# A change to a kernel

A Trainium2 kernel in raw Bass. Each change is traced through the code before it is run; then its result is given, and at the end why.

## The inputs

From the reference program:

~~~python
kernel_name = 'mk_cond_resid_d4_seqx_r4_1ca3c1'
~~~

The reference program's inputs, by name, type and shape:

~~~text
x: float32 [32, 64, 1024]
itok_B_0_15: int32 [32]
itok_B_2_6: int32 [32]
itok_B_78_3631: int32 [32]
itok_B_0_31: int32 [32]
L0_cond_weights: float32 [16, 64, 64]
L1_cond_W_gate: float32 [2752, 1024]
L1_cond_W_up: float32 [2752, 1024]
L1_cond_W_down: float32 [1024, 2752]
L1_cond_A_gate: float32 [1, 16, 16, 1024]
L1_cond_B_gate: float32 [1, 16, 2752, 16]
L1_cond_A_up: float32 [1, 16, 16, 1024]
L1_cond_B_up: float32 [1, 16, 2752, 16]
L1_cond_A_down: float32 [1, 16, 16, 2752]
L1_cond_B_down: float32 [1, 16, 1024, 16]
L2_cond_log_dt: float32 [64]
L2_cond_C: float32 [64, 64, 2]
L2_cond_log_A_real: float32 [64, 64]
L2_cond_A_imag: float32 [64, 64]
L2_cond_D: float32 [64]
L3_cond_weights: float32 [32, 64, 64]
L3_cond_biases: float32 [32, 1, 64]
~~~

## The kernel

This version passes the check below. Parts that the changes do not touch are left out, as marked.

~~~python
from contextlib import ExitStack
import concourse.bass as bass
import numpy as np
from concourse import mybir
ALU = mybir.AluOpType
ACT = mybir.ActivationFunctionType
F32 = mybir.dt.float32
F32R = mybir.dt.float32r
I32 = mybir.dt.int32
P = 128
B, C, T = 32, 64, 1024
F, RANK = 2752, 16
NCOND, NLORA, NSUBJ = 16, 16, 32
NST = 64
NCH = 4
CB = B // NCH
TOK = CB * C
KB = T // P
PAIRS = B // 2
CP = CB // 2
# ... lines 21 to 23 left out
GU = 2 * FULL + 1
D0 = 12
HB = CB // 2
HT = TOK // 2
AD0_U, REST_U, AD1_U, DOWN0A_U, AD2_U, DOWN0B_U = range(2 + 2 * FULL, 8 + 2 * FULL)
AD_UNITS = {AD0_U: (0, 8), AD1_U: (8, 15), AD2_U: (15, FB)}
# ... lines 30 to 32 left out
assert REST * 2 == P and HB * RANK * 2 == P and DOWN1_U % 2 == 0 and TOK == 512
LS = 32
KROW = T + P
TRING, URING = 4, 4
ROUND = 1.5 * 2.0 ** 23
LN2_HI, LN2_LO = 0.693359375, -2.12194440e-4
CONSTS_WBD, CONSTS = 3, 14
TAIL = FULL // 2 + 1
KG_TH, KG_U, KG_V, KG_UE, KG_VE = 23, 32, 36, 37, 38
KG_UV, KG_K = 73, 75
KA_ALL = 9
TWO_PI = 6.283185
def build(nc, x, cond, lora, length, subj, w0, wgu, wd, agu, ad, bgu, bd, log_dt, c_ri, log_ar, a_im,
          d_skip, w3, bias, out):
    ctx = ExitStack()
    with ctx:
        def sem(name):
            return ctx.enter_context(nc.semaphore(name))
        def dram(name, shape):
            return nc.dram_tensor(name, shape, F32).ap()
        agu_of = dram("agu_of_batches", (NCH, P, CB * 2 * KB * RANK))
        ad_of = dram("ad_of_batches", (NCH, P, CB, FB * RANK))
        bgu_of = dram("bgu_of_batches", (NCH, HB * RANK, GU + 1, 2, P))
        bd_of = dram("bd_of_batches", (NCH, HB * RANK, KB, 2, P))
        x1_dram = dram("x1_dram", (NCH, P, KB, TOK))
        k_dram = dram("k_dram", (C, KROW))
        base = (nc.sbuf_base + 63) // 64 * 64
        def place(at, items):
            tiles = []
            for name, shape, dt in items:
                tiles.append(nc.alloc_sbuf_tensor_at(name, shape, dt, offset=at))
                at += (int(np.prod(shape[1:])) * 4 + 63) // 64 * 64
            assert at <= nc.sbuf_usable_end, (at, nc.sbuf_usable_end)
            return tiles, at
        (ids, ident, wbd, mask4, len_i, len_f, mask, bcol, ug), at = place(base, [
            ("ids", [1, 4, B], I32), ("ident", [P, P], F32), ("wbd", [P, PAIRS, P], F32),
            ("mask4", [P, HB], F32),
            ("len_i", [P, B], I32), ("len_f", [P, B], F32),
            ("mask", [P, KB, B], F32), ("bcol", [P, PAIRS], F32), ("ug", [P, URING, KB, B], F32)])
        (jj, ph, e_last, dd, kzero), at = place(at, [
            ("jj", [P, LS], F32), ("ph", [P, 1], F32), ("e_last", [LS, 1], F32), ("dd", [LS, C], F32),
            ("kzero", [C, P], F32)])
# ... lines 75 to 78 left out
        (x1out, spare), at = place(x1out_base, [
            ("x1out", [P, 2, TOK], F32), ("spare", [P, KB - 5, TOK], F32)])
        (xlo, xhi), raw_base = place(at, [("xlo", [P, KB, TOK], F32R), ("xhi", [P, KB, TOK], F32R)])
        (x1s,), end = place(stage_base, [("x1s", [P, NCH, KB, TOK], F32)])
# ... lines 83 to 87 left out
        (act_hi, act_lo), at = place(act_base, [
            ("act_hi", [P, FB, TOK], F32R), ("act_lo", [P, FULL, TOK], F32R)])
        small = "aim cre cim adt w1 w2 adt32 wc tmp th s1 c1 sh em er ei n2 qr qi cr ci al be".split()
        (uu, ux, *sm), at = place(act_base + TAIL * TOK * 4, [
            ("uu", [P, C, LS], F32), ("ux", [P, C, LS], F32)] + [("s4_" + n, [P, C], F32) for n in small])
        assert at <= act_base + FB * TOK * 4
        s = dict(zip(small, sm))
        (vv, ue, ex_x, ex_k, ex_r, ex_p, ex_t, ex_i), at = place(act_base + (FB + TAIL) * TOK * 4, [
            ("vv", [P, C, LS], F32), ("ue", [P, C, LS], F32)] + [
            (n, [P, 2, C], I32 if n == "ex_i" else F32) for n in "ex_x ex_k ex_r ex_p ex_t ex_i".split()])
        assert at <= act_base + (FB + FULL) * TOK * 4
# ... lines 99 to 107 stand in the diff
        ids_in = sem("ids_in")
        par_in = sem("par_in")
# ... lines 110 to 118 stand in the diff
        ka = sem("kernel_step_act")
        kp = sem("kernel_step_pe")
        kzero_ready = sem("kzero_ready")
        k_stored = sem("k_stored")
        silu_table = sem("silu_table")
        x_in = [sem(f"x_in{q}") for q in range(CP)]
        l0_done = sem("l0_done")
        l0_hi = sem("l0_hi")
        l0_lo = sem("l0_lo")
# ... lines 128 to 137 left out
        res_step = sem("res_step")
        x1_ready = sem("x1_ready")
        x1_stored = [sem(f"x1_stored{i}") for i in range(2)]
        mask_ready = sem("mask_ready")
        w3_in = sem("w3_in")
        w3_ready = sem("w3_ready")
        x1_in = sem("x1_in")
        toep_in = [sem(f"toep_in{i}") for i in range(TRING)]
        ug_ready = sem("ug_ready")
        toep_ready = sem("toep_ready")
        conv_done = sem("conv_done")
# ... lines 149 to 157 stand in the diff
        def nth(c, u):
            return c * US + (u // 2 + 1)
        xr = x.rearrange("(c q p) t -> c p q t", c=NCH, q=CP)
        outr = out.rearrange("(n p) t -> n p t", p=P)
        def split_views(u):
            i = u % 2
            if u < 2:
                r = raw[:, i, 0:KB, :].rearrange("p a b -> p (a b)").rearrange(
                    "p (b g k r) -> p g b k r", b=HB, g=2, r=RANK)
                v = [t[:, i, 0:KB, :].rearrange("p k (g b r) -> p g b k r", g=2, r=RANK) for t in (whi, wlo)]
                return [(r[:, g], v[0][:, g], v[1][:, g]) for g in range(2)]
            if u in AD_UNITS:
                k0, k1 = AD_UNITS[u]
                n = k1 - k0
# ... lines 172 to 178 left out
        def _(sp):
            def load_x(c):
                for q in range(CP):
                    if not (isinstance(c, int) and c == 0):
                        sp.wait_ge(l0_done, (c - 1) * CP + q + 1)
                    sp.dma_start(xn[:, q, :], xr[c, :, q, :]).then_inc(x_in[q], 16)
            def load_unit(c, u, parts):
                i = u % 2
                sp.wait_ge(lo_done[i], nth(c, u))
                for dst, src in parts:
                    sp.dma_start(dst, src).then_inc(raw_in[i], 16)
            def flat(i, a, b):
                return raw[:, i, :, :].rearrange("p a b -> p (a b)")[:, a:b]
            def load_b(i, k, of, block):
                n = of.shape[1] if block is None else 2
                src = of if block is None else of[:, bass.ds(block, 1), :, :].rearrange("p o f m -> p (o f) m")
                for rows in (slice(0, 64), slice(64, P)):
                    sp.dma_start(raw[rows, i, k:k + n, :], src).then_inc(raw_in[i], 16)
# ... lines 197 to 212 stand in the diff
                    sp.wait_ge(bgu_in, CB * 16)
                with sp.Fori(0, FULL) as f:
                    for g in range(2):
                        sp.wait_ge(lo_done[g], nth(c, 2) + f)
                        sp.dma_start(raw[:, g, 0:KB, :], wgu[2 * f + g]).then_inc(raw_in[g], 16)
                        load_b(g, KB, bgu_of[c], 2 * f + g)
                def load_a_down(u):
                    k0, k1 = AD_UNITS[u]
                    w = (k1 - k0) * RANK
                    dst = flat(u % 2, 0, CB * w).rearrange("p (b w) -> p b w", w=w)
                    load_unit(c, u, [(dst[:, a:b, :], ad_of[c, :, a:b, k0 * RANK:k1 * RANK])
                                     for a, b in ((0, 3), (3, 6), (6, CB))])
                def load_down_a(i, lb):
                    for k in range(0, D0, D0 // 3):
                        sp.dma_start(raw[:, i, k:k + D0 // 3, :],
                                     wd[lb, :, k:k + D0 // 3, :]).then_inc(raw_in[i], 16)
                def load_down_b(i, lb):
                    sp.dma_start(raw[:, i, 0:FB - D0, :], wd[lb, :, D0:FB, :]).then_inc(raw_in[i], 16)
                    load_b(i, FB - D0, bd_of[c], lb)
                if first:
                    sp.wait_ge(gathered, CB * 2 * 16)
# ... lines 234 to 245 left out
                else:
                    sp.wait_ge(l0_done, NCH * CP)
                    for i in range(2):
                        sp.wait_ge(x1_stored[i], 16 + 16 * (NCH - 1) * KB // 2)
                    sp.dma_start(x1s[:, 0, :, :], x1_dram[0]).then_inc(x1_in, 16)
                def load_down(lb):
                    for i, load in enumerate((load_down_a, load_down_b)):
                        sp.wait_ge(lo_done[i], nth(c, DOWN1_U) + lb - 1)
# ... lines 254 to 258 left out
                for lb in (1, 2):
                    load_down(lb)
                sp.wait_ge(t_ready, 1 + NCH * 5)
                sp.wait_ge(act_done, 1 + NCH * FB)
                sp.dma_start(x1s[:, 1, :, :], x1_dram[1]).then_inc(x1_in, 16)
                with sp.Fori(3, KB) as lb:
                    load_down(lb)
            for row, src in enumerate((cond, lora, subj)):
                sp.dma_start(ids[0:1, row, :], src).then_inc(ids_in, 16)
            load_x(0)
            gather_a_0()
            chunk(0, True, False)
            with sp.Fori(1, NCH - 1) as c:
# ... lines 272 to 278 stand in the diff
                sp.dma_start(rtoep[:, j, :], kt[h]).then_inc(toep_in[j], 16)
            load_x1(0, KB - 2)
            load_x1(KB - 2, KB - 1)
            sp.wait_ge(k_stored, 32)
            for i in range(2):
                sp.wait_ge(lo_done[i], 1 + NCH * US)
# ... lines 285 to 287 left out
            sp.wait_ge(unit_done[1], 1 + NCH * US)
            for j in range(RAW_TILES, TRING):
                load_toep(j, j)
            with sp.Fori(1, C // TRING) as g:
                for j in range(TRING):
# ... lines 293 to 299 stand in the diff
        @block.gpsimd
        def _(pool):
            made = [0]
            def const(ins):
                ins.then_inc(consts, 1)
                made[0] += 1
                pool.wait_ge(consts, made[0])
# ... lines 307 to 309 left out
            const(pool.memset(wbd[:, :, :], 0.0))
            const(pool.memset(ident[:, :], 0.0))
            select(ident[:, :], ALU.not_equal, 1.0, 0, [[-1, P]], 1)
            assert made[0] == CONSTS_WBD
            wv = wbd[:, :, :].rearrange("p n (g d) -> p n g d", g=2)
            def gather_w(n, g, key_row, table, landed):
                k = pool.value_load(ids[0:1, key_row, bass.ds(2 * n + g, 1)], min_val=0,
                                    max_val=table.shape[0] - 1)
                pool.dma_start(wv[64 * g:64 * g + 64, bass.ds(n, 1), g, :],
                               table[bass.ds(k, 1)].rearrange("o c d -> c o d")).then_inc(landed, 16)
                return k
            def add_identity(n0, n1):
                w = wbd[:, n0:n1, :]
                return pool.tensor_tensor(w, w, ident[:, :].unsqueeze(1).to_broadcast([P, n1 - n0, P]), ALU.add)
            def gather_b_gate_up(c, half, b, k, landed):
                pool.dma_start(bgu_of[c, bass.ds(b * RANK, RANK), :, half, :], bgu[k]).then_inc(landed, 16)
            def lora_key(c, half, b):
                return pool.value_load(ids[0:1, 1, bass.ds(c * CB + b + half * HB, 1)], min_val=0,
                                       max_val=NLORA - 1)
            def gather_lora(c, half, b, gate_up, down):
                k = lora_key(c, half, b)
                wa = 2 * KB * RANK
                rows = bass.ds(b * RANK, RANK)
                if gate_up:
                    pool.dma_start(agu_of[c, :, bass.ds((b + half * HB) * wa, wa)],
                                   agu[k]).then_inc(gathered, 16)
                    gather_b_gate_up(c, half, b, k, gathered)
                if down:
                    pool.dma_start(ad_of[c, :, b + half * HB, :], ad[k]).then_inc(gathered, 16)
                    pool.dma_start(bd_of[c, rows, :, half, :], bd[k]).then_inc(gathered, 16)
            pool.wait_ge(ids_in, 48)
            with pool.Fori(0, CP) as n:
                gather_w(n, 0, 0, w0, w0_in)
            for m in (mask4[0:64, :], mask4[64:P, :]):
# ... lines 344 to 359 stand in the diff
            const(pool.memset(ph[C:P, :], 0.0))
            const(pool.memset(e_last[:, :], 0.0))
            select(e_last[:, :], ALU.not_equal, 1.0, 1 - LS, [[0, 1]], 1)
            assert made[0] == CONSTS
            pool.memset(kzero[:, :], 0.0).then_inc(kzero_ready, 1)
            with pool.Fori(CP, PAIRS) as n:
                for g in range(2):
                    gather_w(n, g, 0, w0, w0_in)
            pool.wait_ge(w0_in, 16 * (B - CP))
            add_identity(CP, PAIRS).then_inc(w0_ready, 1)
            for half in range(2):
                with pool.Fori(0, HB) as b:
                    gather_lora(0, half, b, False, True)
            pool.wait_ge(gathered, CB * 2 * 16)
            pool.wait_ge(kzero_ready, 1)
            pool.dma_start(k_dram[:, T:KROW], kzero[:, :]).then_inc(k_stored, 16)
            pool.wait_ge(kg, KG_K)
            pool.dma_start(k_dram[:, 0:T].rearrange("h (a j) -> a h j", j=LS),
                           ksb[:, :, :]).then_inc(k_stored, 16)
            with pool.Fori(1, NCH) as c:
                for half in range(2):
                    with pool.Fori(0, HB) as b:
                        gather_lora(c, half, b, True, True)
                pool.wait_ge(gathered, (c * CB * 4 + CB * 2) * 16)
            pool.iota(mask[:, :, :], pattern=[[P, KB], [0, B]], base=0, channel_multiplier=1,
                      allow_small_or_imprecise_dtypes=True).then_inc(mask_ready, 1)
            pool.wait_ge(l0_done, NCH * CP)
            with pool.Fori(0, PAIRS) as n:
                for g in range(2):
                    k = gather_w(n, g, 2, w3, w3_in)
                    pool.dma_start(bcol[64 * g:64 * g + 64, bass.ds(n, 1)],
                                   bias[bass.ds(k, 1), :].rearrange("o d -> d o")).then_inc(w3_in, 16)
            pool.wait_ge(w3_in, 2 * 16 * B)
            add_identity(0, PAIRS).then_inc(w3_ready, 1)
            pool.wait_ge(x1_in, 16 * 5)
            pool.wait_ge(x1_ready, CREDIT_X1 + NCH * KB)
            x1h = x1s[:, :, :, :].rearrange("p c l (b h) -> p l c b h", h=C)
            with pool.Fori(0, C // URING) as g:
                for j in range(URING):
# ... lines 399 to 404 stand in the diff
            act.wait_ge(consts, 1)
            for b in range(1, CB, 2):
# ... lines 407 to 425 stand in the diff
                fn(ux[:, :, :], ux[:, :, :], ACT.Sin, TWO_PI)
            def sines_of_step():
                act.wait_ge(kg, KG_TH)
# ... lines 429 to 441 left out
            def hi(c, u):
                i = u % 2
                n = nth(c, u)
                act.wait_ge(raw_in[i], n * 48)
                act.wait_ge(unit_done[i], n)
                for r, w_hi, _ in split_views(u):
                    ins = act.activation(w_hi, r, ACT.Copy)
                ins.then_inc(hi_done[i], 1)
            act.activation(silu[0:1, 0:1], ids[0:1, 0, 0:1].bitcast(F32), ACT.Silu).then_inc(silu_table, 1)
            act.wait_ge(silu_table, 1)
            def chunk(c, first, last):
                act.wait_ge(x1_ready, c * KB + CREDIT_X1)
                for q in range(CP):
                    act.wait_ge(l0_done, c * CP + q + 1)
                    b = L0B + 2 * (q % 2)
                    act.activation(xhi[:, :, q * P:(q + 1) * P],
                                   ps[:, b:b + 2, :].rearrange("p b (k m) -> p (b k) m", m=P),
                                   ACT.Copy).then_inc(l0_hi, 1)
                if first:
                    hi(c, 0)
                hi(c, 1)
                if not first:
                    act.dma_start(x1_dram[bass.ds(c - 1, 1), :, KB - 1, :].rearrange("o p t -> (o p) t"),
                                  x1out[:, 1, :]).then_inc(x1_stored[1], 16)
                def width_block(f, after_gate=None, after_up=None):
                    for g, more in ((0, after_gate), (1, after_up)):
                        act.wait_ge(raw_in[g], (nth(c, 2) + f) * 48)
                        act.wait_ge(unit_done[g], nth(c, 2) + f)
                        act.activation(whi[:, g, 0:KB + 2, :], raw[:, g, 0:KB + 2, :],
                                       ACT.Copy).then_inc(hi_done[g], 1)
# ... lines 472 to 475 left out
                    act.activation(silu[:, :], ps[:, GATE, :], ACT.Silu).then_inc(silu_done, 1)
                if first:
# ... lines 478 to 488 left out
                act.activation(silu[0:REST, :], ps[0:REST, GATE, :], ACT.Silu).then_inc(silu_done, 1)
                hi(c, AD2_U)
                hi(c, DOWN0B_U)
                def store(lb, par):
                    if last:
                        return
                    act.wait_ge(x1_ready, c * KB + lb + (1 + CREDIT_X1))
                    act.dma_start(x1_dram[c, :, lb, :], x1out[:, par, :]).then_inc(x1_stored[par], 16)
                with act.Fori(0, KB // 2 - 1) as h:
                    for par in range(2):
                        for i in range(2):
# ... lines 500 to 502 left out
                            act.activation(whi[:, i, :, :], raw[:, i, :, :], ACT.Copy).then_inc(hi_done[i], 1)
                        store(h * 2 + par, par)
                hi(c, UNITS - 2)
                hi(c, UNITS - 1)
                store(KB - 2, 0)
                if not last:
                    hi(c + 1, 0)
            chunk(0, True, False)
            with act.Fori(1, NCH - 1) as c:
                chunk(c, False, False)
            chunk(NCH - 1, False, True)
            act.wait_ge(unit_done[1], 1 + NCH * US)
            with act.Fori(0, C // TRING) as g:
                for j in range(TRING):
# ... lines 517 to 529 stand in the diff
                for k in range(first, first + nblk):
                    for n, (wt, r) in enumerate(((whi, r_hi), (whi, r_lo), (wlo, r_hi))):
                        ins = pe.matmul(bank, wt[:, w, k, :], r(k), start=start and k == first and n == 0,
                                        stop=stop and k == first + nblk - 1 and n == 2)
                return ins
            def s4d_kernel():
                pe.wait_ge(kg, KG_UV)
                per_bank = 512 // LS
                for h in range(C):
                    hb = h % per_bank
                    ins = pe.matmul(ps[0:LS, 4 + h // per_bank, hb * LS:(hb + 1) * LS], uu[:, h, :],
                                    vv[:, h, :], start=True, stop=True)
                ins.then_inc(kp, 1)
            def chunk(c, first):
                pe.wait_ge(w0_ready, 1 if first else 2)
                for q in range(CP):
                    pe.wait_ge(x_in[q], c * 16 + 16)
                    if q >= 2:
                        pe.wait_ge(l0_lo, c * CP + q - 1)
                    b = L0B + 2 * (q % 2)
                    for k in range(KB):
                        ins = pe.matmul(ps[:, b + k // 4, (k % 4) * P:(k % 4) * P + P],
                                        xn[:, q, k * P:(k + 1) * P],
                                        wbd[:, bass.ds(c * CP + q, 1), :].rearrange("p o d -> p (o d)"),
                                        start=True, stop=True)
                    ins.then_inc(l0_done, 1)
                pe.wait_ge(x1_ready, c * KB + CREDIT_X1)
                for u in range(2):
                    pe.wait_ge(l0_lo, c * CP + 2 * u + 2)
                    pe.wait_ge(lo_done[u], nth(c, u) + 1)
                    t0 = u * TOK // 2
                    products(ps[:, DOWN + u, 0:TOK // 2], u, KB, lambda k: xhi[:, k, t0:t0 + TOK // 2],
                             lambda k: xlo[:, k, t0:t0 + TOK // 2], True, True).then_inc(unit_done[u], 1)
                def x_hi(k):
                    return xhi[:, k, :]
                def x_lo(k):
                    return xlo[:, k, :]
                def lora_b(bank, w, k, g, stop=True):
                    for half in range(2):
                        for n, wt in enumerate((whi, wlo)):
                            ins = pe.matmul(bank[:, half * HT:half * HT + HT], wt[:, w, k + half, :],
                                            t_hl[:, g, half, :], start=False, stop=stop and half == 1 and n == 1)
                    return ins
                def width_block(f):
# ... lines 574 to 577 left out
                    lora_b(ps[:, GATE, :], 0, KB, 0).then_inc(unit_done[0], 1)
# ... lines 579 to 581 left out
                    lora_b(ps[:, UP, :], 1, KB, 1).then_inc(unit_done[1], 1)
# ... lines 583 to 588 left out
                def a_down(u):
                    k0, k1 = AD_UNITS[u]
                    pe.wait_ge(act_done, c * FB + k1 + 1)
                    pe.wait_ge(lo_done[u % 2], nth(c, u) + 1)
                    for k in range(k0, k1):
                        for half in range(2):
                            w = (whi, wlo)[half][:, u % 2, k - k0, :]
                            cols = slice(half * HT, half * HT + HT)
                            ins = pe.matmul(ps[:, TDB + half, 0:HT], w, act_hi[:, k, cols], start=k == 0,
                                            stop=k == FULL)
                            if k < FULL:
                                ins = pe.matmul(ps[0:P // 2, TDB + half, 0:HT], w[:, 0:P // 2],
                                                act_lo[:, k, cols], start=False, stop=False)
                    ins.then_inc(unit_done[u % 2], 1)
                def rests():
# ... lines 604 to 608 left out
                    lora_b(ps[:, GATE, :], i, KB + 2, 1).then_inc(unit_done[i], 1)
                def down_a(i, par, lb, n):
                    pe.wait_ge(x1_ready, c * KB + lb + (CREDIT_X1 - 1))
# ... lines 612 to 639 left out
            with pe.Fori(0, C // TRING) as g:
                for j in range(TRING):
# ... lines 642 to 645 left out
                    y = ps[:, j % 2, 0:KB * B]
                    u = ug[:, j % URING, :, :].rearrange("p l b -> p (l b)")
                    for d in range(KB):
                        ins = pe.matmul(y[:, d * B:], toep[:, j, d * P:(d + 1) * P], u[:, 0:(KB - d) * B],
                                        start=d == 0, stop=d == KB - 1)
                    ins.then_inc(conv_done, 1)
            pe.wait_ge(x2_done, C + CREDIT_Y)
# ... lines 653 to 674 stand in the diff
                dve.sem_inc(lo_done[i], 1)
                dve.sem_inc(unit_done[i], 1)
                dve.sem_inc(x1_stored[i], 16)
            dve.sem_inc(silu_done, 1)
# ... lines 679 to 682 left out
            dve.sem_inc(x1_ready, CREDIT_X1)
# ... lines 684 to 687 left out
            def did(ins):
                ins.then_inc(kg, 1)
                step[0] += 1
            def after(n=None):
                dve.wait_ge(kg, step[0] if n is None else n)
            def per_h(t):
                return t[:, :].unsqueeze(2).to_broadcast([P, C, LS])
            powers = jj[:, :].unsqueeze(1).to_broadcast([P, C, LS])
# ... lines 696 to 703 stand in the diff
                did(ts(te, ke, ROUND, -ROUND, ALU.add, ALU.add))
                after()
                did(ts(ke, te, -126.0, 127.0, ALU.max, ALU.min))
                after()
                did(stt(re_, ke, -LN2_HI, xe, ALU.mult, ALU.add))
                after()
                did(stt(re_, ke, -LN2_LO, re_, ALU.mult, ALU.add))
                did(ts(te, ke, 127.0, 2.0 ** 23, ALU.add, ALU.mult))
                after()
                did(dve.tensor_copy(ex_i[:, :, :], te))
                did(ts(pe_, re_, 1 / 5040, None, ALU.mult))
# ... lines 715 to 754 left out
            def v_angles():
                did(tt(vv[:, :, :], per_h(s["w1"]), powers, ALU.mult))
                after()
                did(ts(vv[:, :, :], vv[:, :, :], ph[:, 0:1], None, ALU.add))
                after()
                did(ts(ve[:, :, :], vv[:, :, :], ROUND, -ROUND, ALU.add, ALU.add))
                after()
            def v_angles_to_turns_and_u_exponents():
                did(tt(vv[:, :, :], vv[:, :, :], ve[:, :, :], ALU.subtract))
                assert step[0] == KG_V, step
                after()
                did(tt(ue[:, :, :], per_h(s["adt32"]), powers, ALU.mult))
                assert step[0] == KG_UE, step
            def v_exponents():
# ... lines 769 to 775 stand in the diff
                did(tt(a("sh"), a("sh"), a("sh"), ALU.mult))
                did(tt(a("n2"), a("ea"), a("ea"), ALU.mult))
                did(tt(a("cr"), a("aim"), a("aim"), ALU.mult))
                after()
                did(dve.reciprocal(a("tmp"), a("tmp")))
                did(tt(a("n2"), a("n2"), a("cr"), ALU.add))
# ... lines 782 to 786 left out
                did(stt(a("ei"), a("em"), 1.0, a("s1"), ALU.add, ALU.mult))
# ... lines 788 to 835 left out
            def f32(t):
                return t.bitcast(F32)
            def lo(c, u):
                i = u % 2
                dve.wait_ge(hi_done[i], nth(c, u))
                for r, w_hi, w_lo in split_views(u):
                    ins = tt(w_lo, r, f32(w_hi), ALU.subtract)
                ins.then_inc(lo_done[i], 1)
            TS0 = 0
            TSC = 10
            def lora_t_gate_up(c, u):
# ... lines 847 to 849 left out
                tt(t32[:, cols].rearrange("p (b n) -> p b n", n=C),
                   ps[:, DOWN + u, 0:HT].rearrange("p (b n) -> p b n", n=C),
                   mask4[:, :].unsqueeze(2).to_broadcast([P, HB, C]), ALU.mult).then_inc(t_step, 1)
# ... lines 853 to 856 left out
                for g in range(2):
                    mine, other = slice(64 * g, 64 * g + 64), slice(64 - 64 * g, P - 64 * g)
                    dve.wait_ge(t_step, n + 2 + g)
                    tt(t_hl[other, g, u, :], t32[mine, cols], f32(t_hl[mine, g, u, :]),
                       ALU.subtract).then_inc(t_ready, 1)
            def lora_t_down(c):
# ... lines 863 to 866 left out
                dve.tensor_copy(halves, ps[64:P, TDB:TDB + 2, 0:HT]).then_inc(t_step, 1)
                dve.wait_ge(t_step, n + 1)
                tt(halves, halves, ps[0:64, TDB:TDB + 2, 0:HT], ALU.add).then_inc(t_step, 1)
# ... lines 870 to 876 left out
                tt(t_hl[64:P, 0, :, :], halves, f32(t_hl[0:64, 0, :, :]), ALU.subtract).then_inc(t_ready, 1)
            full = slice(0, P)
            def gate_up(c, f, rows, up):
# ... lines 880 to 882 left out
                tt(act32[rows, :], silu[rows, :], up, ALU.mult).then_inc(mul_done, 1)
                dve.wait_ge(mul_done, n + 2)
                if rows == full:
                    a_hi, a_lo = (t[:, bass.ds(f, 1), :].rearrange("p o t -> p (o t)") for t in (act_hi, act_lo))
                else:
                    a_hi, a_lo = act_hi[rows, FULL, :], act_hi[REST:P, FULL, :]
                dve.tensor_copy(a_hi, act32[rows, :]).then_inc(act_hi_done, 1)
                dve.wait_ge(act_hi_done, n + 1)
                tt(a_lo, act32[rows, :], f32(a_hi), ALU.subtract).then_inc(act_done, 1)
# ... lines 892 to 906 stand in the diff
                    b = L0B + 2 * (q % 2)
                    sl = slice(q * P, (q + 1) * P)
                    tt(xlo[:, :, sl], ps[:, b:b + 2, :].rearrange("p b (k m) -> p (b k) m", m=P),
                       f32(xhi[:, :, sl]), ALU.subtract).then_inc(l0_lo, 1)
                if first:
                    lo(c, 0)
                lo(c, 1)
                if first:
                    dve.wait_ge(consts, CONSTS)
                lo(c, 2)
                for u in range(2):
                    dve.wait_ge(unit_done[u], nth(c, u) + 1)
                    lora_t_gate_up(c, u)
                lo(c, 3)
                if first:
                    step_exponents_and_angles()
                def width_block(f):
                    for g in range(2):
                        dve.wait_ge(hi_done[g], nth(c, 2) + f)
                        tt(wlo[:, g, 0:KB + 2, :], raw[:, g, 0:KB + 2, :], f32(whi[:, g, 0:KB + 2, :]),
                           ALU.subtract).then_inc(lo_done[g], 1)
# ... lines 928 to 939 left out
                with dve.Fori(TAIL + 1 if first else 1, FULL) as f:
                    width_block(f)
                lo(c, AD0_U)
                dve.wait_ge(unit_done[1], nth(c, REST_U - 2) + 1)
                gate_up(c, FULL - 1, full, ps[:, UP, :])
                lo(c, REST_U)
                lo(c, AD1_U)
                lo(c, DOWN0A_U)
                gate_up(c, FULL, slice(0, REST), ps[REST:P, GATE, :])
                lo(c, AD2_U)
                lo(c, DOWN0B_U)
                dve.wait_ge(unit_done[0], nth(c, AD2_U) + 1)
# ... lines 952 to 957 stand in the diff
                        for i in range(2):
                            dve.wait_ge(hi_done[i], nth(c, DOWN1_U) + lb)
                            tt(wlo[:, i, :, :], raw[:, i, :, :], f32(whi[:, i, :, :]),
# ... lines 961 to 968 stand in the diff
                residual(c, KB - 1, 1, last)
            chunk(0, True, False)
            with dve.Fori(1, NCH - 1) as c:
                chunk(c, False, False)
            dve.tensor_copy(len_f[:, :], len_i[:, :]).then_inc(mask_ready, 1)
            dve.wait_ge(mask_ready, 2)
            tt(mask[:, :, :], mask[:, :, :], len_f[:, :].unsqueeze(1).to_broadcast([P, KB, B]),
               ALU.is_lt).then_inc(mask_ready, 1)
            chunk(NCH - 1, False, True)
            dve.wait_ge(mask_ready, 3)
            dve.wait_ge(x1_in, 16 * 5)
            x1h = x1s[:, :, :, :].rearrange("p c l (b h) -> p l c b h", h=C)
            with dve.Fori(0, C // 2) as g:
                for j in range(2):
# ... lines 983 to 985 left out
                    tt(yv[:, j, :, :], ps[:, j, 0:KB * B].rearrange("p (l b) -> p l b", b=B), mask[:, :, :],
                       ALU.mult).then_inc(y_done, 1)
                    dve.wait_ge(y_done, h + (1 + CREDIT_Y))
# ... lines 989 to 1002 stand in the diff
           L2_cond_D, L3_cond_weights, L3_cond_biases):
    import concourse.bacc as bacc
    from concourse.bass_utils import run_bass_kernel_spmd
    n = np.asarray
    cut = FULL * P
    def gate_up_blocks(gate, up, axis_rows):
        g, u = gate[:, :cut].reshape(-1, FULL, P), up[:, :cut].reshape(-1, FULL, P)
        return np.stack([g, u], 2).reshape(-1, 2 * FULL, P)
    wg, wu = n(L1_cond_W_gate).T, n(L1_cond_W_up).T
    w = np.concatenate([gate_up_blocks(wg, wu, T), np.concatenate([wg[:, cut:], wu[:, cut:]], 1)[:, None]], 1)
    wgu = w.reshape(KB, P, GU, P).transpose(2, 1, 0, 3)
    bg = n(L1_cond_B_gate)[0].transpose(0, 2, 1).reshape(NLORA * RANK, F)
    bu = n(L1_cond_B_up)[0].transpose(0, 2, 1).reshape(NLORA * RANK, F)
    zero = np.zeros((NLORA * RANK, REST), np.float32)
    bgu = np.concatenate([gate_up_blocks(bg, bu, 0).reshape(NLORA * RANK, -1), bg[:, cut:], zero, zero,
                          bu[:, cut:]], 1).reshape(NLORA, RANK, GU + 1, P)
    a = np.stack([n(L1_cond_A_gate)[0], n(L1_cond_A_up)[0]], 1)
    agu = a.reshape(NLORA, 2, RANK, KB, P).transpose(0, 4, 1, 3, 2).reshape(NLORA, P, -1)
# ... lines 1021 to 1043 left out
~~~

## The check

Each version is built for the chip and then run in the instruction-level simulator with its race detector on. The run must end, and the outputs must be finite and agree with the reference within bounds. A version can fail by a data race, a semaphore race, a deadlock, NaN or inf, wrong values, a read of memory that it has not written, or a refusal by the build. The simulator fills memory that was never written with NaN and refuses most reads of bytes that still belong to an earlier tile.

## Change 1, to the kernel above

~~~diff
--- before.py
+++ after.py
@@ -99,9 +99,10 @@
         s |= {"dt_": ex_x[:, 0, :], "ea": ex_x[:, 1, :]}
         (ve,), _ = place(x1out_base, [("ve", [P, C, LS], F32)])
         (ksb,), _ = place(x1out_base, [("ksb", [LS, C, LS], F32)])
-        (rtoep, toep, yv, x2n, ostage), _ = place(raw_base, [
+        (rtoep, toep, yv, x2hi, x2lo, ostage, w3hi, w3lo), _ = place(raw_base, [
             ("rtoep", [P, TRING, T], F32), ("toep", [P, TRING, T], F32), ("yv", [P, 2, KB, B], F32),
-            ("x2n", [P, 2, T], F32), ("ostage", [P, 2, T], F32)])
+            ("x2hi", [P, 2, T], F32R), ("x2lo", [P, 2, T], F32R), ("ostage", [P, 2, T], F32),
+            ("w3hi", [P, PAIRS, P], F32R), ("w3lo", [P, PAIRS, P], F32R)])
         RAW_TILES = 2 * 12 * P // T
         ps = ctx.enter_context(nc.psum_tensor("ps", [P, 8, 512], F32))
         GATE, UP, DOWN, TDB, L0B = 0, 1, 2, 6, 4
@@ -110,9 +111,8 @@
         consts = sem("consts")
         w0_first_in = sem("w0_first_in")
         w0_in = sem("w0_in")
-        c_in = sem("c_in")
         w0_ready = sem("w0_ready")
-        agu_in = sem("agu_in")
+        agu_in = [sem(f"agu_in{i}") for i in range(2)]
         bgu_in = sem("bgu_in")
         gathered = sem("gathered")
         kg = sem("kernel_step")
@@ -149,9 +149,12 @@
         y_done = sem("y_done")
         x2_done = sem("x2_done")
         turned = sem("turned")
-        x2n_ready = sem("x2n_ready")
+        w3_hi = sem("w3_hi")
+        w3_lo = sem("w3_lo")
+        x2_hi = sem("x2_hi")
+        x2_lo = sem("x2_lo")
         l3_done = sem("l3_done")
-        out_ready = sem("out_ready")
+        out_ready = [sem(f"out_ready{i}") for i in range(2)]
         out_stored = [sem(f"out_stored{i}") for i in range(2)]
         CREDIT_CONV, CREDIT_Y, CREDIT_X1 = TRING, 2, 2
         block = ctx.enter_context(nc.Block())
@@ -197,16 +200,16 @@
             def gather_a_0():
                 sp.wait_ge(ids_in, 48)
                 wa = 2 * KB * RANK
-                for b in range(CB):
+                for b in range(HB):
                     k = sp.value_load(ids[0:1, 1, b:b + 1], min_val=0, max_val=NLORA - 1)
-                    sp.dma_start(agu_of[0, :, b * wa:(b + 1) * wa], agu[k]).then_inc(agu_in, 16)
+                    sp.dma_start(agu_of[0, :, b * wa:(b + 1) * wa], agu[k]).then_inc(agu_in[0], 16)
             def chunk(c, first, last):
-                if first:
-                    sp.wait_ge(agu_in, CB * 16)
-                else:
+                if not first:
                     sp.wait_ge(gathered, (c * CB * 4 + CB * 2) * 16)
                 n = HB * 2 * KB * RANK
                 for u in range(2):
+                    if first:
+                        sp.wait_ge(agu_in[u], HB * 16)
                     load_unit(c, u, [(flat(u, a, b), agu_of[c, :, u * n + a:u * n + b])
                                      for a, b in ((0, n // 2), (n // 2, 3 * n // 4), (3 * n // 4, n))])
                 if first:
@@ -272,7 +275,7 @@
                 chunk(c, False, False)
             chunk(NCH - 1, False, True)
             def load_x1(k0, k1):
-                sp.wait_ge(x1_ready, CREDIT_X1 + (NCH - 1) * KB + k1)
+                sp.wait_ge(res_step, (NCH - 1) * KB + k1)
                 sp.dma_start(x1s[:, 2, k0:k1, :], x1_dram[2, :, k0:k1, :]).then_inc(x1_in, 16)
             kt = bass.AP(k_dram.tensor, 0, [[KROW, C], [1, P], [1, T]])
             def load_toep(h, j):
@@ -293,7 +296,8 @@
                     sp.wait_ge(toep_ready, g * TRING + (j + 1))
                     load_toep(g * TRING + j, j)
             for n in range(PAIRS):
-                sp.wait_ge(out_ready, n + 1)
+                for i in range(2):
+                    sp.wait_ge(out_ready[i], n + 1)
                 sp.dma_start(outr[n], ostage[:, n % 2, :]).then_inc(out_stored[n % 2], 16)
             for i in range(2):
                 sp.wait_ge(out_stored[i], 16 * PAIRS // 2)
@@ -344,16 +348,20 @@
                 const(pool.memset(m, 0.5))
                 select(m, ALU.is_ge, 0.0, 0, [[-RANK, HB]], 1)
                 select(m, ALU.is_ge, 0.0, RANK - 1, [[RANK, HB]], -1)
-            pool.wait_ge(w0_in, 16 * CP)
-            pool.wait_ge(w0_first_in, 16 * CP)
-            add_identity(0, CP).then_inc(w0_ready, 1)
             for half in range(2):
                 with pool.Fori(0, HB) as b:
                     gather_b_gate_up(0, half, b, lora_key(0, half, b), bgu_in)
+            def load(dst, src):
+                pool.dma_start(dst, src).then_inc(par_in, 16)
+            load(ex_x[:, 0, :], log_dt.partition_broadcast(P))
             for g in range(2):
                 rows = slice(64 * g, 64 * g + 64)
-                pool.dma_start(s["cre"][rows, :], c_ri[0]).then_inc(c_in, 16)
-                pool.dma_start(s["cim"][rows, :], c_ri[1]).then_inc(c_in, 16)
+                load(ex_x[rows, 1, :], log_ar)
+                load(s["aim"][rows, :], a_im)
+                load(s["cre"][rows, :], c_ri[0])
+                load(s["cim"][rows, :], c_ri[1])
+            load(dd[:, :], d_skip.partition_broadcast(LS))
+            load(len_i[:, :], length.partition_broadcast(P))
             const(pool.iota(jj[:, :], pattern=[[-1, LS]], base=LS - 1, channel_multiplier=0,
                             allow_small_or_imprecise_dtypes=True))
             const(pool.memset(ph[0:C, :], 0.25))
@@ -399,6 +407,9 @@
                     pool.wait_ge(conv_done, g * URING + (j + 1 - URING + CREDIT_CONV))
                     pool.tensor_copy(ug[:, j, :, :].rearrange("p l (c b) -> p l c b", c=NCH),
                                      x1h[:, :, :, :, g * URING + j]).then_inc(ug_ready, 1)
+            pool.wait_ge(w3_hi, 1)
+            pool.tensor_tensor(w3lo[:, :, :], wbd[:, :, :], w3hi[:, :, :].bitcast(F32),
+                               ALU.subtract).then_inc(w3_lo, 1)
         @block.scalar
         def _(act):
             act.wait_ge(ids_in, 48)
@@ -407,19 +418,14 @@
                 k = act.value_load(ids[0:1, 0, b:b + 1], min_val=0, max_val=NCOND - 1)
                 act.dma_start(wbd[C:P, b // 2, C:P],
                               w0[bass.ds(k, 1)].rearrange("o c d -> c (o d)")).then_inc(w0_first_in, 16)
-            def load(dst, src):
-                act.dma_start(dst, src).then_inc(par_in, 16)
-            load(ex_x[:, 0, :], log_dt.partition_broadcast(P))
-            for g in range(2):
-                rows = slice(64 * g, 64 * g + 64)
-                load(ex_x[rows, 1, :], log_ar)
-                load(s["aim"][rows, :], a_im)
-            load(dd[:, :], d_skip.partition_broadcast(LS))
-            load(len_i[:, :], length.partition_broadcast(P))
+            wa = 2 * KB * RANK
+            for b in range(HB, CB):
+                k = act.value_load(ids[0:1, 1, b:b + 1], min_val=0, max_val=NLORA - 1)
+                act.dma_start(agu_of[0, :, b * wa:(b + 1) * wa], agu[k]).then_inc(agu_in[1], 16)
             def fn(dst, src, f, scale=1.0):
                 act.activation(dst, src, f, scale=scale).then_inc(ka, 1)
             def sine_u():
-                act.wait_ge(par_in, 7 * 16)
+                act.wait_ge(par_in, 11 * 16)
                 act.wait_ge(kg, KG_U)
                 fn(uu[:, :, :], uu[:, :, :], ACT.Sin, TWO_PI)
             def sine_u_quarter():
@@ -517,13 +523,25 @@
                     act.wait_ge(toep_in[j], g * 16 + 16)
                     act.wait_ge(conv_done, g * TRING + (j + 1))
                     act.activation(toep[:, j, :], rtoep[:, j, ::-1], ACT.Copy).then_inc(toep_ready, 1)
-            for n in range(PAIRS):
+            act.wait_ge(w3_ready, 1)
+            act.activation(w3hi[:, :, :], wbd[:, :, :], ACT.Copy).then_inc(w3_hi, 1)
+            def x2_hi_part(n):
                 act.wait_ge(turned, n + 1)
                 if n >= 2:
                     act.wait_ge(l3_done, n - 1)
                 b = 2 * (n % 2)
-                act.activation(x2n[:, n % 2, :], ps[:, b:b + 2, :].rearrange("p a t -> p (a t)"),
-                               ACT.Copy).then_inc(x2n_ready, 1)
+                act.activation(x2hi[:, n % 2, :], ps[:, b:b + 2, :].rearrange("p a t -> p (a t)"),
+                               ACT.Copy).then_inc(x2_hi, 1)
+            x2_hi_part(0)
+            x2_hi_part(1)
+            for n in range(PAIRS):
+                act.wait_ge(l3_done, n + 1)
+                if n >= 2:
+                    act.wait_ge(out_stored[n % 2], 16 * (n // 2))
+                act.activation(ostage[:, n % 2, T // 2:T], ps[:, 5 + 2 * (n % 2), :], ACT.Identity,
+                               bias=bcol[:, n:n + 1]).then_inc(out_ready[1], 1)
+                if n + 2 < PAIRS:
+                    x2_hi_part(n + 2)
         @block.tensor
         def _(pe):
             def products(bank, w, nblk, r_hi, r_lo, start, stop, first=0):
@@ -653,22 +671,27 @@
             pe.wait_ge(w3_ready, 1)
             def turn(n):
                 if n >= 2:
-                    pe.wait_ge(x2n_ready, n - 1)
+                    pe.wait_ge(x2_lo, n - 1)
                 for k in range(KB):
                     ins = pe.transpose(ps[:, 2 * (n % 2) + k // 4, (k % 4) * P:(k % 4) * P + P],
                                        x1s[:, n // CP, k, (n % CP) * P:(n % CP) * P + P], ident[:, :])
                 ins.then_inc(turned, 1)
             turn(0)
+            turn(1)
             for n in range(PAIRS):
-                if n + 1 < PAIRS:
-                    turn(n + 1)
-                pe.wait_ge(x2n_ready, n + 1)
+                pe.wait_ge(x2_lo, n + 1)
+                if n == 0:
+                    pe.wait_ge(w3_lo, 1)
                 if n >= 2:
-                    pe.wait_ge(out_ready, n - 1)
+                    for i in range(2):
+                        pe.wait_ge(out_ready[i], n - 1)
                 for k in range(2):
-                    ins = pe.matmul(ps[:, 4 + 2 * (n % 2) + k, :], wbd[:, n, :],
-                                    x2n[:, n % 2, k * 512:(k + 1) * 512], start=True, stop=True)
+                    for m, (w, x2) in enumerate(((w3hi, x2hi), (w3hi, x2lo), (w3lo, x2hi))):
+                        ins = pe.matmul(ps[:, 4 + 2 * (n % 2) + k, :], w[:, n, :],
+                                        x2[:, n % 2, k * 512:(k + 1) * 512], start=m == 0, stop=m == 2)
                 ins.then_inc(l3_done, 1)
+                if n + 2 < PAIRS:
+                    turn(n + 2)
         @block.vector
         def _(dve):
             for i in range(2):
@@ -696,8 +719,13 @@
             tt, ts, stt = dve.tensor_tensor, dve.tensor_scalar, dve.scalar_tensor_tensor
             def a(n):
                 return s[n][:, :]
+            dve.wait_ge(consts, CONSTS_WBD)
+            dve.wait_ge(w0_in, 16 * CP)
+            dve.wait_ge(w0_first_in, 16 * CP)
+            tt(wbd[:, 0:CP, :], wbd[:, 0:CP, :], ident[:, :].unsqueeze(1).to_broadcast([P, CP, P]),
+               ALU.add).then_inc(w0_ready, 1)
             def step_exponents_and_angles():
-                dve.wait_ge(par_in, 7 * 16)
+                dve.wait_ge(par_in, 11 * 16)
                 xe, ke, re_, pe_, te = (t[:, :, :] for t in (ex_x, ex_k, ex_r, ex_p, ex_t))
                 did(ts(ke, xe, float(1 / np.log(2)), None, ALU.mult))
                 after()
@@ -769,7 +797,6 @@
                 did(tt(ve[:, :, :], per_h(s["adt"]), powers, ALU.mult))
                 assert step[0] == KG_VE, step
             def coefficients():
-                dve.wait_ge(c_in, 64)
                 dve.wait_ge(ka, KA_ALL)
                 after()
                 did(ts(a("tmp"), a("th"), -1.0, 1.0, ALU.mult, ALU.add))
@@ -892,15 +919,20 @@
             def residual(c, lb, par, last):
                 dve.wait_ge(unit_done[1], nth(c, DOWN0B_U) + lb + 1)
                 if last:
+                    dve.wait_ge(res_step, c * KB + lb + 1)
                     o = x1s[:, NCH - 1, bass.ds(lb, 1), :].rearrange("p o t -> p (o t)")
-                else:
-                    dve.wait_ge(x1_stored[par], c * (KB // 2 * 16) + (lb - par) * 8 + 16)
-                    o = x1out[:, par, :]
+                    tt(o, ps[:, DOWN + par, :], o, ALU.add).then_inc(x1_ready, 1)
+                    return
+                dve.wait_ge(x1_stored[par], c * (KB // 2 * 16) + (lb - par) * 8 + 16)
+                o = x1out[:, par, :]
                 tt(o, ps[:, DOWN + par, :], f32(xhi[:, bass.ds(lb, 1), :]).rearrange("p o t -> p (o t)"),
                    ALU.add).then_inc(res_step, 1)
                 dve.wait_ge(res_step, c * KB + lb + 1)
                 tt(o, o, f32(xlo[:, bass.ds(lb, 1), :]).rearrange("p o t -> p (o t)"),
                    ALU.add).then_inc(x1_ready, 1)
+            def fold_x0(lb):
+                tt(x1s[:, NCH - 1, bass.ds(lb, 1), :], f32(xhi[:, bass.ds(lb, 1), :]),
+                   f32(xlo[:, bass.ds(lb, 1), :]), ALU.add).then_inc(res_step, 1)
             def chunk(c, first, last):
                 for q in range(CP):
                     dve.wait_ge(l0_hi, c * CP + q + 1)
@@ -952,6 +984,8 @@
                 lora_t_down(c)
                 if first:
                     dve.wait_ge(k_stored, 32)
+                if last:
+                    fold_x0(0)
                 with dve.Fori(0, KB // 2 - 1) as h:
                     for par in range(2):
                         lb = h * 2 + par
@@ -961,8 +995,12 @@
                                ALU.subtract).then_inc(lo_done[i], 1)
                             if i == 0:
                                 residual(c, lb, par, last)
+                                if last:
+                                    fold_x0(lb + 1)
                 lo(c, UNITS - 2)
                 residual(c, KB - 2, 0, last)
+                if last:
+                    fold_x0(KB - 1)
                 lo(c, UNITS - 1)
                 if not last:
                     lo(c + 1, 0)
@@ -989,14 +1027,23 @@
                     xh = x1h[:, :, :, :, h]
                     tt(xh, xh, yv[:, j, :, :].rearrange("p l (c b) -> p l c b", c=NCH),
                        ALU.add).then_inc(x2_done, 1)
+            def x2_lo_part(n):
+                dve.wait_ge(x2_hi, n + 1)
+                if n >= 2:
+                    dve.wait_ge(l3_done, n - 1)
+                b = 2 * (n % 2)
+                tt(x2lo[:, n % 2, :], ps[:, b:b + 2, :].rearrange("p a t -> p (a t)"),
+                   f32(x2hi[:, n % 2, :]), ALU.subtract).then_inc(x2_lo, 1)
+            x2_lo_part(0)
+            x2_lo_part(1)
             for n in range(PAIRS):
                 dve.wait_ge(l3_done, n + 1)
                 if n >= 2:
                     dve.wait_ge(out_stored[n % 2], 16 * (n // 2))
-                ts(ostage[:, n % 2, :], ps[:, 4 + 2 * (n % 2):6 + 2 * (n % 2), :].rearrange("p a t -> p (a t)"),
-                   bcol[:, n:n + 1], None, ALU.add).then_inc(out_ready, 1)
-def blocks(a, n):
-    return a.reshape(n, P, -1).transpose(1, 0, 2)
+                ts(ostage[:, n % 2, 0:T // 2], ps[:, 4 + 2 * (n % 2), :], bcol[:, n:n + 1], None,
+                   ALU.add).then_inc(out_ready[0], 1)
+                if n + 2 < PAIRS:
+                    x2_lo_part(n + 2)
 def kernel(x, itok_B_0_15, itok_B_2_6, itok_B_78_3631, itok_B_0_31, L0_cond_weights, L1_cond_W_gate,
            L1_cond_W_up, L1_cond_W_down, L1_cond_A_gate, L1_cond_B_gate, L1_cond_A_up, L1_cond_B_up,
            L1_cond_A_down, L1_cond_B_down, L2_cond_log_dt, L2_cond_C, L2_cond_log_A_real, L2_cond_A_imag,
~~~

### Trace

1. The hunks, in order:
   - Placement at `raw_base`: `x2n` becomes `x2hi` and `x2lo`; `w3hi` and `w3lo` are added.
   - Semaphores: `c_in`, `x2n_ready` go; `agu_in` and `out_ready` become pairs; `w3_hi`, `w3_lo`, `x2_hi`, `x2_lo` are new.
   - SP: `gather_a_0` issues half of the A gathers; `load_x1` waits on `res_step`; the output loop waits on both `out_ready`.
   - Pool: two waits and `add_identity(0, CP)` go; 12 DMAs of parameters arrive; `w3lo` is computed at the end.
   - ACT: issues the other A gathers; waits `par_in` 11*16; makes `w3hi`, `x2hi` and half of each output.
   - PE: two turns of lookahead, three F32R products per half.
   - DVE: adds the identity to `wbd[:, 0:CP, :]`; `fold_x0` in the last chunk; `x2lo` and half of each output.

2. Sizes at `raw_base`, per partition: 16384 (`rtoep`) + 16384 (`toep`) + 2048 (`yv`) + 8192*3 (`x2hi`, `x2lo`, `ostage`) + 8192*2 (`w3hi`, `w3lo`) = 75776 bytes. The activations behind `raw_base` occupy 22*2048 + 21*2048 bytes, so the range falls within memory already used. `w3hi` is written by ACT after its Toeplitz loop, whose `conv_done` waits put it after PE's chunk work. The placement closes.

3. A gathers: CB = 8, HB = 4. SP issues b = 0..3 on `agu_in[0]`, ACT b = 4..7 on `agu_in[1]`. SP waits HB*16 = 64 on each before the unit that reads that half. Each wait is the full sum of its semaphore, so no partial count can meet it.

4. Parameter loads: 1 + 2*4 + 1 + 1 = 11 DMAs on `par_in`, and both readers wait `11 * 16`, the full total. The removed `dve.wait_ge(c_in, 64)` is covered, since `cre` and `cim` are now in the 11. (Step 1 said 12 DMAs; the number is 11.)

5. The move of the first identity add. Before, Pool ran `pool.wait_ge(w0_in, 16 * CP)`, then `pool.wait_ge(w0_first_in, 16 * CP)`, then the add, and only afterwards issued further gathers on `w0_in`. CP = 4, so the first loop `gather_w(n, 0, 0, w0, w0_in)` gives 4*16 = 64. The later loop `with pool.Fori(CP, PAIRS)` issues 12*2 = 24 DMAs, 384 more, total 448 = 16*(B-CP).

6. Question: does anything now hold the 24 later gathers until DVE has passed `dve.wait_ge(w0_in, 16 * CP)`? Pool between the two loops issues the masks with `const` (waits on `consts` only), the `bgu_in` gathers, the 11 loads, more consts, and the `kzero` memset. None of them waits on `w0_in`, `w0_ready` or anything DVE increments. So the later gathers can be in flight while one of the first four is not complete, and their increments can carry `w0_in` to 64. The Trainium skill's DMA page says exactly this: with DMAs in flight sharing one semaphore, a wait can pass on the later one's early engine completions, and completion is not in issue order. DVE would then add to `wbd[0:64, n, 0:64]` while a gather is still writing it. The suspicion stands.

7. Second question, on the signal: `w0_ready` is incremented by DVE for blocks 0..3 and by Pool's `add_identity(CP, PAIRS).then_inc(w0_ready, 1)` for blocks 4..15. PE waits `pe.wait_ge(w0_ready, 1 if first else 2)`. Pool's add needs `w0_in` 448 only. DVE's needs `consts`, `w0_in` and also `w0_first_in`, which comes from ACT's DMAs. No edge runs from DVE's add to Pool's. So value 1 can be met by Pool's increment alone, and PE would read `wbd` blocks 0..3 without the identity. Before, both increments came from Pool, in order. This is a wait that different increments can meet. The wait for 2 in later chunks is a full total and is fine.

8. `consts` on DVE: `CONSTS_WBD` = 3, and Pool waits after each const increment, so 3 means the zero of `wbd` and `ident` are complete. That closes.

9. `fold_x0`, c = 3: `res_step` stands at 24. fold(0) gives 25, and residual(0) waits 25. Loop lb = 0..5 folds 1..6, then residual(6) waits 31, fold(7) gives 32, residual(7) waits 32. `load_x1(0, 6)` waits 30, that is folds 0..5 completed, after which `xhi` and `xlo` of those blocks are no longer read: residual now reads only PSUM and `x1s[:, 3]`. `x1_ready` still rises by one per block. The placement of `stage_base` is left out, so its overlap cannot be told; the fold comes after `unit_done[0]` of `AD2_U`, thus after the gate and up products that read `xhi`.

10. The last layer. n = 0: turn(0) fills banks 0-1, turn(1) banks 2-3; ACT writes `x2hi`, DVE waits `x2_hi` 1 and reads the same banks after it. PE waits `x2_lo` 1 and `w3_lo` 1, writes banks 4-5. turn(2) waits `x2_lo` 1, so both readers are done with banks 0-1. Slot 0 of `x2hi` is rewritten for n = 2 after `l3_done` 1. ACT reads bank 5 and DVE bank 4, separate banks. n = 2 product waits both `out_ready` 1. `ostage` slot 0 at n = 2 waits `out_stored[0]` 16. At n = 15 the final output is stored after both halves. No cycle among PE, ACT, DVE and SP appears.

11. `w3lo` on Pool reads and writes SBUF only, legal; it waits `w3_hi`, which itself follows `w3_ready`. `bias=bcol[:, n:n + 1]` is a [P, 1] fp32 operand, covered by `w3_ready`.

12. Weighing: two faults arise at the start, both from moving one add off Pool. First met is DVE's `w0_in` wait of 64, which the 24 later gathers can meet; next is PE's `w0_ready` wait of 1, met by either engine. Both are missing orderings, present on every schedule even if the values happen to be right. The data race on `wbd` is only their consequence. The forecast is a semaphore race reported at one of these waits.

Verdict before the run: it fails with a semaphore race (chance of passing: 10 in 100).

### Result

The version failed with a semaphore race.

~~~text
SemaphoreRace: Pool (I-977) increments semaphore 104:w0_in from 64 to 80 and is not ordered after DVE (I-3963)'s wait for it >= 64, which can be met by Pool (I-840) (incremented it to 16), Pool (I-840) (incremented it to 32), Pool (I-840) (incremented it to 48), Pool (I-840) (incremented it to 64) and also by Pool (I-840) (incremented it to 32), Pool (I-840) (incremented it to 48), Pool (I-840) (incremented it to 64) and this update: on hardware the wait may pass after either.
~~~

## Trying a fix

Step 6 found it: I-977 is a later gather on `w0_in`, taking 64 to 80; I-3963 is DVE's wait for 64; I-840 is the first gathers. Step 7's `w0_ready` shares the root. Waiting for DVE's add before the later loop orders both, leaving Pool's earlier DMAs unblocked.

~~~diff
--- before.py
+++ after.py
@@ -371,4 +371,5 @@
             assert made[0] == CONSTS
             pool.memset(kzero[:, :], 0.0).then_inc(kzero_ready, 1)
+            pool.wait_ge(w0_ready, 1)
             with pool.Fori(CP, PAIRS) as n:
                 for g in range(2):
~~~

DVE increments `w0_ready` after its `w0_in` wait, so gathers behind Pool's new wait cannot carry that count to 64. Pool's own `w0_ready` increment becomes the second, so PE's wait for 1 means DVE's add. DVE's add needs only three early consts, the first gathers and ACT's DMAs, so no cycle appears among printed lines. Totals stay at 448 and 2. The remaining risk is a hidden fault in the fold or last layer, whose placement is partly left out. Chance of passing: 85 in 100.

The patched version passed the check.

The run confirms that the one wait clears the reported race and that the check sees no other fault; the patched version was not run on a chip. It cures the fault and keeps the moved add. It gives up overlap: the 24 later gathers write blocks 4 to 15, which DVE's add does not touch, yet now wait for it. A semaphore of their own would free them, but PE's wait for 1 on `w0_ready` could then still be met by either engine's increment.

## Why change 1 failed

For a wait for at least a count, an increment that the wait did not count, but that can meet it in place of one that it counted, is safe only when it is ordered after the wait, or after the increments that the wait counted. The message applies that rule. In the kernel before the change Pool passed its own wait for 64 before it issued the later gathers, and both increments of `w0_ready` came from Pool in order.

A chip can be harmed, though this was not run: the Trainium skill's DMA page says that with two DMAs in flight on one semaphore a wait can pass before the earlier one has fully landed. DVE could then add the identity to `wbd` bytes that a gather is still writing.

The trace in hindsight. The forecast before the first run was right, and step 6 decided it. Step 1's "12 DMAs of parameters" is false: 1 + 2*4 + 1 + 1 = 11, as step 4 corrected. Step 2's claim that the range "falls within memory already used" rested on left-out lines, since the placement of `act_base` is not printed.

Step 7's second fault follows from the printed code, but the message does not report it; in the patched version Pool's wait for `w0_ready` puts its own increment behind DVE's. The patch does not touch the code of steps 9 to 11, and the check raised nothing there in the patched version.

To carry over. When a wait and the work behind it move from the engine that issues the DMAs to another engine, check whether the issuing engine still holds back its later DMAs on the same semaphore, and whether the semaphore signalled afterwards now has two unordered sources.
